# A change to a kernel

A Trainium2 kernel in raw Bass for eight cores. Each change is traced through the code before it is run; then its result is given, and at the end why.

## The inputs

From the reference program:

~~~python
kernel_name = 'mk_sandwich_d1_jaxref_1024_ee7b4f'
~~~

The reference program's inputs, by name, type and shape, before any split over the cores:

~~~text
L0_attn_x: float32 [8, 2048, 1024]
L0_attn_wq: float32 [1024, 1024]
L0_attn_wk: float32 [1024, 1024]
L0_attn_wv: float32 [1024, 1024]
L0_attn_wgq: float32 [1024, 512]
L0_attn_wgk: float32 [1024, 512]
L0_attn_wgv: float32 [1024, 512]
L0_attn_r_out_w: float32 [512, 1024]
L0_attn_gate_local_w: float32 [16, 64]
L0_attn_gate_remote_w: float32 [16, 64]
L0_attn_w_out: float32 [1024, 1024]
L0_ffn_packed_weight: int32 [262144]
L0_ffn_weight_scale: float32 [1]
L0_ffn_bias: float32 [1024]
~~~

## The kernel

This version passes the check below. Parts that the changes do not touch are left out, as marked.

~~~python
import contextlib
import numpy as np
import concourse.bass as bass
import concourse.mybir as mybir
from concourse.bass_utils import run_bass_kernel_spmd
from concourse.alu_op_type import AluOpType as OP
F32 = mybir.dt.float32
BF16 = mybir.dt.bfloat16
I32 = mybir.dt.int32
AF = mybir.ActivationFunctionType
AX = mybir.AxisListType.X
S = 2048
D = 1024
NT = 16
ND = 4
NSLOT = NT * ND
NEG = -1.0e30
MAGIC = 12582912.0
NUNIT = 24
def projection(i):
    return i if i < 8 else i + 4
class Count:
    def __init__(self, sem):
        self.sem = sem
        self.n = 0
    def inc(self, instr):
        self.n += 1
        instr.then_inc(self.sem, 1)
        return self.n
def build_program():
    nc = bass.Bass("TRN2", target_bir_lowering=False, detect_race_conditions=False)
    def hbm_in(name, shape, dt=F32):
        return nc.dram_tensor(name, shape, dt, kind="ExternalInput").ap()
# ... lines 34 to 51 left out
    y_h = nc.dram_tensor("y", [S, D], F32, kind="ExternalOutput").ap()
    def scratch(name, shape):
        return nc.dram_tensor(name, shape, F32, kind="Internal").ap()
# ... lines 55 to 61 left out
    sb = lambda name, shape, dt=F32: es.enter_context(nc.sbuf_tensor(name, shape, dt))
    sem = lambda name: es.enter_context(nc.semaphore(name))
    def generation(*tensors):
        with contextlib.ExitStack() as g:
            return [g.enter_context(nc.sbuf_tensor(*t)) for t in tensors]
    def region(name, size, *generations):
        out = [generation(*g) for g in generations]
        sb(name, [128, size])
        return out
    with es:
# ... lines 72 to 92 left out
        k_ring, v_ring, q_ring = (kr0, kr1, kr2, kr3), (vr0, vr1, vr2, vr3), (qr0, qr1)
        v_diff, Pb, PT, P2 = (vd0, vd1), (Pb0, Pb1), (PTa, PTb), (P2a, P2b)
# ... lines 95 to 132 left out
        xs, mix, remg, z = (xs0, xs1), (mx0, mx1), (rm0, rm1), (z0, z1)
# ... lines 134 to 138 left out
        ppS = es.enter_context(nc.psum_tensor("ppS", [128, 4, 512], F32))
        psum = [ppS[:, i] for i in range(4)]
        psum += [es.enter_context(nc.psum_tensor(f"pp{i}", [128, 512], F32))[:] for i in range(4, 8)]
# ... lines 142 to 173 left out
        p_sc, p_pt, p_pv, p_w = sem("p_sc"), sem("p_pt"), sem("p_pv"), sem("p_w")
# ... lines 175 to 188 left out
        v_nm, v_p2, v_r, v_mix = sem("v_nm"), sem("v_p2"), sem("v_r"), sem("v_mix")
# ... lines 190 to 194 left out
        def width(bk):
            return 64 * (bk + 1)
        def off(bk):
            return 32 if bk < 7 else 0
        def chunks(bk):
            return [min(128, width(bk) - 128 * c) for c in range((bk + 2) // 2)]
        def sync_program(E):
            def load_x(t):
                if t >= 4:
                    E.wait_ge(v_h, t - 3)
                E.dma_start(out=x_ring[t % 4][:], in_=x_h[128 * t:128 * (t + 1), :]
                            ).then_inc(d_x[t % 4], 16)
            def load_w(i, right):
                m, slot = i % 4, i % 2
                if i >= 2:
                    E.wait_ge(p_3 if right else p_2, projection(i - 2) + 1)
                    E.wait_ge(g_t, 4 * (i - 2) + 4)
                    if i < 6:
                        E.wait_ge(v_gr2 if right else v_gl, i - 1)
                E.dma_start(out=w_raw[slot][:, 2 * right:2 * right + 2],
                            in_=(wk_h if i // 4 % 2 else wq_h)[m][:, 2 * right:2 * right + 2
                                                                   ].rearrange(
                                "p c (k n) -> p c k n", n=128)
                            ).then_inc((d_wr if right else d_wl)[slot], 16)
            def load_vB(n, t):
                E.dma_start(out=t[:], in_=wv_h[n]).then_inc(d_vB[n], 16)
# ... lines 221 to 277 left out
            def load_pk(i):
                if i:
                    E.wait_ge(v_pk, 4 * i)
                E.dma_start(out=pk0[:], in_=packed_h[:, 2 * i:2 * i + 2]).then_inc(d_pk, 16)
# ... lines 282 to 288 left out
            def load_wout(k):
                if k == 0:
                    E.wait_ge(p_m, 8)
                E.dma_start(out=(wo_b if k >= 4 else wo_a)[:, k % 4], in_=wout_h[:, k]
                            ).then_inc(d_wo, 16)
            def load_k(T):
                E.dma_start(out=k_ring[T % 4][:], in_=k_d[T]).then_inc(d_k[T % 4], 16)
            def load_v(T):
                E.dma_start(out=v_ring[T % 4][:], in_=v_d[T]).then_inc(d_v[T % 4], 16)
            def load_q(T):
                E.dma_start(out=q_ring[T % 2][:], in_=q_d[T]).then_inc(d_q[T % 2], 16)
            def load_rem(T):
                E.dma_start(out=remg[T % 2][:], in_=rem_d[T]).then_inc(d_rm[T % 2], 16)
            def load_xs(T):
                E.dma_start(out=xs[T % 2][:], in_=x_h[128 * T:128 * (T + 1), :]
                            ).then_inc(d_xs[T % 2], 16)
            def store_rem(bk):
                for mp in range(4):
                    n = 4 * bk + mp
                    E.wait_ge(v_rm, n + 1)
                    E.dma_start(out=rem_d[2 * bk:2 * bk + 2, :, 256 * mp:256 * (mp + 1)
                                          ].rearrange("t p n -> p t n"),
                                in_=rst[n % 2][:]).then_inc(d_rs[n % 2], 16)
            def spread_gates(bk):
                E.wait_ge(a_grT, 2 * bk + 2)
                E.dma_start(out=gr_d[2 * bk:2 * bk + 2].rearrange("t h n -> h t n"),
                            in_=grT[bk % 2][:]).then_inc(d_gr[bk % 2], 16)
                E.wait_ge(d_gr[bk % 2], 16 * (bk // 2 + 1))
                if bk >= 2:
                    E.wait_ge(v_rm, 4 * (bk - 1))
                for hp in range(2):
                    E.dma_start(out=grb[bk % 2][64 * hp:64 * hp + 64],
                                in_=bass.AP(gr_d.tensor, 4096 * bk + 1024 * hp,
                                            [[0, 64], [2048, 2], [1, 1024]])
                                ).then_inc(d_grb[bk % 2], 16)
# ... lines 324 to 344 left out
                    load_q(1)
            E.wait_ge(p_lsc, 16)
            for i in range(2):
                E.wait_ge(d_rs[i], 16 * 4)
            load_rem(0)
            load_rem(1)
            store_rem(6)
            store_rem(7)
            for i in range(2):
                E.wait_ge(d_rs[i], 16 * 16)
            E.wait_ge(p_r, 32)
            load_xs(0)
            load_xs(1)
            def store_y(f):
                E.wait_ge(g_y, f + 1)
                E.dma_start(out=y_h[128 * f:128 * (f + 1), :], in_=yo[f % 2][:]
                            ).then_inc(d_y[f % 2], 16)
            for T in range(2, NT):
                E.wait_ge(p_sc, 4 * ND * (T - 1))
                if T >= 3:
                    load_k(T)
                load_q(T)
                if T >= 3:
                    E.wait_ge(p_pv, ND * (T - 1))
                    if T >= 4:
                        E.wait_ge(g_vd, T - 3)
                    load_v(T)
                E.wait_ge(v_mix, 2 * (T - 1))
                load_rem(T)
                if T >= 3:
                    E.wait_ge(v_y1, T - 2)
                    load_xs(T - 1)
                if T >= 6:
                    store_y(T - 6)
            for f in range(NT - 6, NT):
                if f == NT - 6:
                    E.wait_ge(v_y1, NT - 2)
                    load_xs(NT - 1)
                store_y(f)
            for i in range(2):
                E.wait_ge(d_y[i], 16 * 8)
        def tensor_program(E):
            def transpose_h(t):
                E.wait_ge(v_h, t + 1)
                if t:
                    E.wait_ge(a_hT, 2 * t)
                for half in range(2):
                    for r in range(4):
                        c = 4 * half + r
                        i = E.matmul(psum[6 + half][:, 128 * r:128 * (r + 1)],
                                     h_tm[t % 2][:, 128 * c:128 * (c + 1)], ident[:],
                                     is_transpose=True, start=True, stop=True)
                    i.then_inc(p_hT, 1)
            def factors(u, p):
                P, r = divmod(u, 12)
                block = lambda tb, kh: hfm[:, 2 * P + tb, 4 * kh:4 * kh + 4]
                a = {1: block(0, 0), 2: block(0, 1), 3: h_sum[3], 4: block(1, 1), 5: h_sum[0], 6: h_sum[1],
                     7: h_sum[2]}[p]
                if r >= 8:
                    return a, {1: vB11, 2: vB21, 3: vB22, 4: v_sum[3], 5: v_sum[0], 6: v_sum[1],
                               7: v_sum[2]}[p]
                raw, total = w_raw[r % 2], w_sum[r % 2]
                return a, {1: raw[:, 0], 2: raw[:, 1], 3: raw[:, 3], 4: total[:, 3],
                           5: total[:, 0], 6: total[:, 1], 7: total[:, 2]}[p]
            def wait_weights(u, p):
                P, r = divmod(u, 12)
                if p in (5, 6, 7, 3):
                    E.wait_ge({5: v_s1, 6: g_s2, 7: v_s3, 3: g_s4}[p], 4 * P + 4)
# ... lines 413 to 419 left out
                if p in (1, 2):
                    E.wait_ge(d_wl[i % 2], 16 * (i // 2 + 1))
                elif p == 3:
                    E.wait_ge(d_wr[i % 2], 16 * (i // 2 + 1))
                else:
                    E.wait_ge(g_t, 4 * i + {5: 1, 6: 2, 7: 3, 4: 4}[p])
            def product(u, p, bank, start, done):
# ... lines 427 to 429 left out
                for k in range(4):
                    if r >= 8:
                        j = r - 8
                        i = E.matmul(bank, a[:, k, 128 * j:128 * (j + 1)], b[:, k],
                                     start=start and k == 0, stop=(k == 3),
                                     skip_group_check=True)
                    else:
                        i = E.matmul(bank, b[:, k], a[:, k], start=start and k == 0,
                                     stop=(k == 3), skip_group_check=True)
                i.then_inc(done, 1)
            def piece(u, p, bank, j, done):
                a, b = factors(u, p)
                cols = slice(128 * j, 128 * (j + 1))
                for k in range(4):
                    i = E.matmul(bank[:, cols], b[:, k], a[:, k, cols], start=(j == 0 and k == 0),
                                 stop=(j == 3 and k == 3), skip_group_check=True)
                if j == 3:
                    i.then_inc(done, 1)
            def bank_x(u):
                return psum[(0, 1, 5)[u % 3]]
            def bank_y(u):
                return psum[2 + u % 2]
            def bank_z(u):
                return psum[3 if u == 1 else 4]
            def product_1(u):
                if u >= 3:
                    E.wait_ge(a_c21, u - 2)
                product(u, 1, bank_x(u), True, p_1)
            def product_2(u):
                E.wait_ge(v_c11, u)
                product(u, 2, bank_z(u), True, p_2)
            def product_3(u):
                E.wait_ge(v_c22, u + 1)
                product(u, 3, bank_y(u), False, p_3)
            def product_4(u):
                E.wait_ge(a_u3, u + 1)
                product(u, 4, bank_x(u), False, p_4)
            def product_5(u):
                if u >= 2:
                    E.wait_ge(v_c12, u - 1)
                elif u == 1:
                    E.wait_ge(v_c11, 2)
                product(u, 5, bank_y(u), True, p_5)
            def product_6(u):
                E.wait_ge(a_u1, u + 1)
                product(u, 6, bank_x(u), False, p_6)
            def product_7(u):
                E.wait_ge(a_u2, u + 1)
                product(u, 7, bank_x(u), False, p_7)
# ... lines 479 to 509 left out
            def latents():
                E.wait_ge(d_wg, 32)
                E.wait_ge(v_pool, 16)
                E.wait_ge(a_hT, 32)
                for bank, w in ((6, wgk_s), (7, wgv_s)):
                    for c in range(4):
                        for k in range(8):
                            i = E.matmul(psum[bank][:, 64 * c:64 * c + 64],
                                         w[:, k, 128 * c:128 * (c + 1)], pooled[:, k],
                                         start=(k == 0), stop=(k == 7))
                    i.then_inc(p_gkv, 1)
            def fold():
                E.wait_ge(d_wm, 32)
                E.wait_ge(a_gkv, 4)
                for ib in range(8):
                    if ib >= 2:
                        E.wait_ge(a_m, ib - 1)
                    for c in range(4):
                        i = E.matmul(psum[6 + ib % 2][:, 128 * c:128 * (c + 1)],
                                     wgqT_s[:, c, 128 * ib:128 * (ib + 1)], gkbd[:, c],
                                     start=True, stop=True)
                    i.then_inc(p_m, 1)
            def folded_values(c):
                for half in range(2):
                    n = 2 * c + half
                    if n == 0:
                        E.wait_ge(a_gkv, 4)
                    if n >= 2:
                        E.wait_ge(a_gp, n - 1)
                    E.matmul(psum[6 + n % 2], gvbd[:, c], rout_s[:, c, 512 * half:512 * (half + 1)],
                             start=True, stop=True).then_inc(p_gp, 1)
            for n in range(NUNIT):
                step(n)
# ... lines 543 to 564 left out
            def transpose_latents(t):
                bk = t // 2
                E.wait_ge(v_lp, t + 1)
                if t:
                    E.wait_ge(a_lpT, t)
                for c, rows in enumerate(chunks(bk)):
                    i = E.matmul(psum[5][0:rows, 128 * c:128 * (c + 1)],
                                 lp[t % 2][:, 128 * c:128 * c + rows], ident[:],
                                 is_transpose=True, start=True, stop=True)
                i.then_inc(p_lpT, 1)
                E.wait_ge(v_gr, t + 1)
                if t:
                    E.wait_ge(a_grT, t)
                E.matmul(psum[3][0:16, 0:128], gr_tm[:], ident[:],
                         is_transpose=True, start=True, stop=True).then_inc(p_grT, 1)
            def remote(bk, mp):
                n = 4 * bk + mp
# ... lines 582 to 585 left out
                bank = psum[6 + n % 2]
                rows = chunks(bk)
                for ml in range(2):
                    out = bank[:].rearrange("p (t m n) -> p t m n", t=2, m=2)[:, :, ml]
                    for c, r in enumerate(rows):
                        m = 2 * mp + ml
                        i = E.matmul(out, Gp[0:r, c, 128 * m:128 * (m + 1)], lpT[bk % 2][0:r, c],
                                     start=(c == 0), stop=(c == len(rows) - 1))
                i.then_inc(p_r, 1)
            E.wait_ge(a_m, 8)
# ... lines 596 to 615 left out
            def scores(d):
                t, q = divmod(d, ND)
                if d:
                    E.wait_ge(a_exp, 4 * d)
                else:
                    E.wait_ge(a_gp, 8)
                    E.wait_ge(a_grT, NT)
                if q == 0:
                    E.wait_ge(d_q[t % 2], 16 * (t // 2 + 1))
                    E.wait_ge(d_k[t % 4], 16 * (t // 4 + 1))
                for pair in range(2):
                    for s in range(max(0, 2 - t), 3):
                        for hi in range(2):
                            rows = slice(64 * hi, 64 * hi + 64)
                            p = 2 * q + pair
                            for half in range(2):
                                part = slice(64 * half, 64 * half + 64)
                                a, b = (64 if s == 0 and half else 0), (64 if s == 2 and not half else 128)
                                i = E.matmul(ppS[part, 2 * pair + hi, 128 * s + a:128 * s + b],
                                             q_ring[t % 2][rows, p, part],
                                             k_ring[(t - 2 + s) % 4][rows, p, a:b],
                                             start=True, stop=True,
                                             tile_position=(64 * hi, 64 * half))
                            if s == 2:
                                i.then_inc(p_sc, 1)
            def transpose_p(d, pair):
                t = d // ND
                E.wait_ge(g_sc, 2 * d + pair + 1)
                if d or pair:
                    E.wait_ge(a_pt, 2 * d + pair)
                else:
                    E.wait_ge(v_ls, NT)
                for hi in range(2):
                    for s in range(0 if t else 1, 2):
                        i = E.matmul(psum[4][:, 256 * hi + 128 * s:256 * hi + 128 * (s + 1)],
                                     Pb[d % 2][:, 2 * pair + hi, 128 * s:128 * (s + 1)], ident[:],
                                     is_transpose=True, start=True, stop=True)
                i.then_inc(p_pt, 1)
            def values(d):
                t, q = divmod(d, ND)
                E.wait_ge(a_pt, 2 * d + 2)
                if q == 0:
                    E.wait_ge(d_v[t % 4], 16 * (t // 4 + 1))
                    if t >= 2:
                        E.wait_ge(g_vd, t - 1)
                if d == 0:
                    E.wait_ge(a_lpT, NT)
                elif d % 2 == 0:
                    E.wait_ge(v_mix, d // 2)
                for pair in range(2):
                    p = 2 * q + pair
                    if t >= 2:
                        E.wait_ge(v_p2, 2 * (d - 2 * ND) + pair + 1)
                    for term in range(max(0, 1 - t), 3 if t >= 2 else 2):
                        for hi in range(2):
                            v = (v_ring[(t - 1) % 4], v_ring[(t - 2 if t >= 2 else t) % 4],
                                 v_diff[t % 2])[term]
                            probs = P2[pair][:, hi] if term == 2 else PT[pair][:, hi, term]
                            i = E.matmul(psum[5][64 * hi:64 * hi + 64,
                                                 128 * (p % 4):128 * (p % 4) + 128],
                                         v[:, 128 * p + 64 * hi:128 * p + 64 * hi + 64], probs,
                                         start=(term == max(0, 1 - t)),
                                         stop=(term == (2 if t >= 2 else 1)),
                                         tile_position=(0, 64 * hi))
                i.then_inc(p_pv, 1)
            def out_proj(w, half, *ks):
                for k in ks:
                    if k == 0:
                        E.wait_ge(v_mix, 2 * w + 1)
                        if w or half:
                            E.wait_ge(a_ao, 2 * w + half)
                        else:
                            E.wait_ge(d_wo, 128)
                            E.wait_ge(v_rm, 32)
                    if k == 4:
                        E.wait_ge(v_mix, 2 * w + 2)
                    wo = (wo_b if k >= 4 else wo_a)[:, k % 4, 512 * half:512 * (half + 1)]
                    i = E.matmul(psum[6], mix[w % 2][:, k], wo, start=(k == 0), stop=(k == 7))
                    if k == 7:
                        i.then_inc(p_w, 1)
            def transpose_k(e, half):
                if half:
                    E.wait_ge(a_kT, 2 * e + 1)
                else:
                    E.wait_ge(v_k, e + 1)
                    if e:
                        E.wait_ge(v_z, 2 * e)
                for r in range(4):
                    c = 4 * half + r
                    i = E.matmul(psum[7][:, 128 * r:128 * (r + 1)], u[:, 128 * c:128 * (c + 1)],
                                 ident[:], is_transpose=True, start=True, stop=True)
                i.then_inc(p_kT, 1)
            def ffn(f, half):
                E.wait_ge(a_kT, 2 * f + 2)
                if half:
                    E.wait_ge(v_z, 2 * f + 1)
                if f == 0 and half == 0:
                    E.wait_ge(g_tern, 16)
                for ic in range(8):
                    i = E.matmul(psum[7], kT[:, ic], tern[:, ic, 512 * half:512 * (half + 1)],
                                 start=(ic == 0), stop=(ic == 7))
                i.then_inc(p_f, 1)
            for d in range(ND * (NT + 3)):
                t, q = divmod(d, ND)
                w, e, f = t - 1, t - 2, t - 3
                dense, first, second = 0 <= w < NT, 0 <= e < NT, 0 <= f
                if d < NSLOT:
                    scores(d)
                lo = 4 * (q % 2)
                if dense:
                    out_proj(w, q // 2, lo)
                if 1 <= d <= NSLOT:
                    transpose_p(d - 1, 0)
                if t == 0:
                    remote(6 + q // 2, 2 * (q % 2))
                if dense:
                    out_proj(w, q // 2, lo + 1, lo + 2)
                if 1 <= d <= NSLOT:
                    transpose_p(d - 1, 1)
                if t == 0:
                    remote(6 + q // 2, 2 * (q % 2) + 1)
                if dense:
                    out_proj(w, q // 2, lo + 3)
                if second and q == 0:
                    transpose_k(f, 1)
                if second and q in (1, 2):
                    ffn(f, q - 1)
                if first and q == 3:
                    transpose_k(e, 0)
                if 1 <= d <= NSLOT:
                    values(d - 1)
        def vector_program(E):
            step = Count(v_step)
            def chained(instr):
                E.wait_ge(v_step, step.inc(instr))
            def bn(c, src, half):
                return E.bn_stats(sm[:, c_st + 12 * c + 6 * half:c_st + 12 * c + 6 * half + 6],
                                  src[:, 512 * half:512 * (half + 1)])
            def aggregate(c):
                return E.bn_aggr(col(c_mv + 2 * c, 2), sm[:, c_st + 12 * c:c_st + 12 * c + 12])
# ... lines 756 to 760 left out
            def statistics(t):
                xr = x_ring[t % 4]
                E.wait_ge(d_x[t % 4], 16 * (t // 4 + 1))
                if t:
                    E.wait_ge(v_var1, t)
                bn(0, xr, 0)
                bn(0, xr, 1).then_inc(v_st1, 1)
            def variance(t):
                E.wait_ge(v_st1, t + 1)
                if t:
                    E.wait_ge(a_rs1, t)
                aggregate(0).then_inc(v_var1, 1)
            def normalise(t):
                E.wait_ge(a_rs1, t + 1)
                chained(E.scalar_tensor_tensor(col(c_nb), col(c_mv), -1.0, col(c_rs), OP.mult,
                                               OP.mult))
                if t >= 2:
                    E.wait_ge(p_hT, 2 * (t - 1))
                E.tensor_scalar(h_tm[t % 2][:], x_ring[t % 4][:], col(c_rs), col(c_nb), OP.mult,
                                OP.add).then_inc(v_h, 1)
            def ln1(t):
                statistics(t)
                variance(t)
                normalise(t)
            def pool(t):
                E.wait_ge(a_hT, 2 * t + 2)
                j = t % 4
                E.reduce_sum(pooled[:, :, 4 * t:4 * t + 4],
                             hfm[:, t // 4, :, 128 * j:128 * (j + 1)].rearrange(
                                 "p k (s q) -> p k s q", q=32), axis=AX).then_inc(v_pool, 1)
# ... lines 791 to 823 left out
            def scale(u):
                return 0.125 if u % 12 < 4 else 1.0
            def block_11(u):
                E.wait_ge(p_2, u + 1)
                E.wait_ge(a_u1, u + 1)
                if u:
                    E.wait_ge(d_st[0], 16 * u)
                E.scalar_tensor_tensor(stage[0][:], psum[3 if u == 1 else 4], scale(u), U1[:],
                                       OP.mult, OP.add).then_inc(v_c11, 1)
            def block_22(u):
                E.wait_ge(p_5, u + 1)
                E.wait_ge(a_u3, u + 1)
                if u:
                    E.wait_ge(d_st[2], 16 * u)
                E.scalar_tensor_tensor(stage[2][:], psum[2 + u % 2], scale(u), U3[:],
                                       OP.mult, OP.add).then_inc(v_c22, 1)
            def block_12(u):
                E.wait_ge(p_3, u + 1)
                E.wait_ge(a_u2, u + 1)
                if u:
                    E.wait_ge(d_st[3], 16 * u)
                E.scalar_tensor_tensor(stage[3][:], psum[2 + u % 2], scale(u), U2[:],
                                       OP.mult, OP.add).then_inc(v_c12, 1)
            statistics(0)
            for t in range(8):
# ... lines 849 to 892 left out
            def unpack(n):
                i, pos = divmod(n, 4)
                E.wait_ge(d_pk, 16 * (i + 1))
                if n:
                    E.wait_ge(g_pk, n)
                E.tensor_scalar(pk_t[:], pk0[:], 2 * pos, 3, OP.logical_shift_right, OP.bitwise_and
                                ).then_inc(v_pk, 1)
            E.wait_ge(p_3, NUNIT)
            E.tensor_copy(MW[:, :, 0:32], wg_s[:]).then_inc(v_wgc, 1)
            E.wait_ge(d_small, 80)
            chained(E.tensor_scalar(ws_col, ws_col, 1.0 / 127.0, None, OP.mult))
            def latent_shift(t):
                bk, b = t // 2, t % 2
# ... lines 906 to 910 left out
                seen = psum[4][:, o + w - 64:o + w]
                chained(E.tensor_tensor(seen, seen, lmask[:, b], OP.add))
                every = psum[4][:, o:o + w]
                chained(E.reduce_max(col(c_mx, 8), every.rearrange("p (n h) -> p h n", h=8), axis=AX))
                if t >= 2:
                    E.wait_ge(p_lpT, t - 1)
# ... lines 917 to 920 left out
            def latent_norm(t):
                bk, b = t // 2, t % 2
                w = width(bk)
                E.wait_ge(a_le, 2 * t + 2)
                chained(E.tensor_scalar(gtmp[:], gtmp[:], 1.0, None, OP.add))
                E.reciprocal(gl_s[:, t], gtmp[:, 16:32])
                if t:
                    E.wait_ge(p_grT, t)
                E.reciprocal(gr_tm[:], gtmp[:, 0:16]).then_inc(v_gr, 1)
                probs = lp[b][:, 0:w]
                chained(E.reduce_sum(col(c_sum, 8), probs.rearrange("p (n h) -> p h n", h=8), axis=AX))
                chained(E.reciprocal(col(c_sum, 8), col(c_sum, 8)))
                view = probs.rearrange("p (n h) -> p n h", h=8)
                E.tensor_tensor(view, view, bass.AP(sm, c_sum, [[128, 128], [0, w // 8], [1, 8]]),
                                OP.mult).then_inc(v_lp, 1)
            def gate_remote(bk, mp):
                n = 4 * bk + mp
                E.wait_ge(p_r, n + 1)
                if mp == 0:
                    E.wait_ge(d_grb[bk % 2], 32 * (bk // 2 + 1))
                if n >= 2:
                    E.wait_ge(d_rs[n % 2], 16 * (n // 2))
                E.tensor_tensor(rst[n % 2][:],
                                psum[6 + n % 2].rearrange("p (t n) -> p t n", t=2),
                                grb[bk % 2][:, :, 256 * mp:256 * (mp + 1)], OP.mult
                                ).then_inc(v_rm, 1)
            for t in range(NT):
                latent_shift(t)
                latent_norm(t)
                if t < 4:
                    unpack(t)
                elif t >= 6:
                    unpack(t - 2)
                if t == 5:
                    for mp in range(4):
                        gate_remote(0, mp)
                if t >= 6:
                    gate_remote((t - 4) // 2, 2 * (t % 2))
                    gate_remote((t - 4) // 2, 2 * (t % 2) + 1)
            def shift(d, pair):
                t = d // ND
                heads = ppS[:, 2 * pair:2 * pair + 2]
                every = bass.AP(upper, 0, [[128, 128], [0, 2], [1, 128]])
                oldest = heads[:, :, 0:128] if t >= 2 else bass.AP(sm, 88, [[128, 128], [0, 2],
                                                                            [0, 128]])
                E.wait_ge(p_sc, 4 * d + 2 * pair + 2)
                chained(E.copy_predicated(heads[:, :, 256:384], every, oldest))
                E.reduce_max(col(c_nm + 4 * (d % 2) + 2 * pair, 2),
                             heads[:, :, 128 if t else 256:384], axis=AX, negate=True
                             ).then_inc(v_nm, 1)
            def factor(d):
                t, q = divmod(d, ND)
                c = c_r + 4 * (d % 2)
                E.wait_ge(a_exp, 4 * d + 4)
                if d >= 2:
                    E.wait_ge(g_sc, 2 * d - 2)
                chained(E.reciprocal(col(c, 4), col(c_l + 4 * (d % 2), 4)))
                E.tensor_tensor(col(c, 4), col(c, 4), gl_s[:, t, 4 * q:4 * q + 4], OP.mult
                                ).then_inc(v_r, 1)
            def newest(d, pair):
                E.wait_ge(a_pt, 2 * d + pair + 1)
                E.wait_ge(p_pv, d)
                E.tensor_tensor(P2[pair][:], PT[pair][:, :, 1],
                                bass.AP(lower, 0, [[128, 128], [0, 2], [1, 128]]), OP.mult
                                ).then_inc(v_p2, 1)
            def mix_half(J):
                t, half = divmod(J, 2)
                E.wait_ge(p_pv, 2 * J + 2)
                if half == 0:
                    E.wait_ge(d_rm[t % 2], 16 * (t // 2 + 1))
                if t >= 2:
                    E.wait_ge(p_w, 2 * (t - 1))
                E.tensor_tensor(mix[t % 2][:, 4 * half:4 * half + 4].rearrange("p m n -> p (m n)"),
                                psum[5], remg[t % 2][:, 512 * half:512 * (half + 1)], OP.add
                                ).then_inc(v_mix, 1)
            def residual(e):
                E.wait_ge(a_rs2, e + 1)
                E.scalar_tensor_tensor(col(c_nb2 + e % 3), col(c_mv + 2), -1.0, col(c_rs + 1),
                                       OP.mult, OP.mult)
                if e >= 3:
                    E.wait_ge(g_y, e - 2)
                E.wait_ge(d_xs[e % 2], 16 * (e // 2 + 1))
                E.scalar_tensor_tensor(y1[e % 3][:], ao[e % 2][:], col(c_rs + 1), xs[e % 2][:],
                                       OP.mult, OP.add).then_inc(v_y1, 1)
            def centre(e):
                E.wait_ge(v_var3, e + 1)
                if e:
                    E.wait_ge(p_kT, 2 * e)
                chained(E.tensor_scalar(u[:], y1[e % 3][:], col(c_mv + 4), None, OP.subtract))
            def quantize(e):
                chained(E.reduce_max(col(c_amax), u[:], axis=AX, apply_absolute_value=True))
                E.wait_ge(a_rs3, e + 1)
                chained(E.tensor_scalar(col(c_d), col(c_amax), col(c_rs + 2), 1.0e-5, OP.mult,
                                        OP.max))
                chained(E.reciprocal(col(c_s), col(c_d)))
                chained(E.tensor_scalar(col(c_s), col(c_s), col(c_rs + 2), 127.0, OP.mult, OP.mult))
                E.tensor_scalar(u[:], u[:], col(c_s), MAGIC, OP.mult, OP.add).then_inc(v_k, 1)
                E.tensor_scalar(col(c_fsc + e % 2), col(c_d), ws_col, None, OP.mult)
            def ffn_out(f, half):
                hs = slice(512 * half, 512 * (half + 1))
                E.wait_ge(p_f, 2 * f + half + 1)
                if f >= 2:
                    E.wait_ge(a_n4, f - 1)
                E.scalar_tensor_tensor(z[f % 2][:, hs], psum[7], col(c_fsc + f % 2),
                                       bias_bc[:, hs], OP.mult, OP.add).then_inc(v_z, 1)
            for d in range(ND * (NT + 4)):
                t, q = divmod(d, ND)
                w, e, f, g = t - 1, t - 2, t - 3, t - 4
                dense, first, second, third = 0 <= w < NT, 0 <= e < NT, 0 <= f < NT, 0 <= g < NT
                if d % 2 and 3 <= d <= NSLOT + 1:
                    mix_half((d - 3) // 2)
                if d < NSLOT:
                    shift(d, 0)
                    shift(d, 1)
                if q == 0 and first:
                    E.wait_ge(a_ao, 2 * e + 2)
                    chained(bn(1, ao[e % 2], 1))
                    aggregate(1).then_inc(v_var2, 1)
                if q == 1 and third:
                    E.wait_ge(a_rs4, g + 1)
                    chained(E.scalar_tensor_tensor(col(c_t), col(c_mv + 6), -1.0, col(c_rs + 3),
                                                   OP.mult, OP.mult))
                    E.tensor_tensor(col(c_nb + 3), col(c_t), col(c_nb2 + g % 3), OP.add
                                    ).then_inc(v_nb4, 1)
                if q == 1 and first:
                    E.wait_ge(v_y1, e + 1)
                    bn(2, y1[e % 3], 0)
                if q == 2 and second:
                    ffn_out(f, 0)
                if q == 3 and second:
                    ffn_out(f, 1)
                if 2 * ND < d <= NSLOT:
                    newest(d - 1, 0)
                if d < NSLOT:
                    factor(d)
                if 2 * ND < d <= NSLOT:
                    newest(d - 1, 1)
                if q == 0 and first:
                    residual(e)
                if q == 1 and first:
                    chained(bn(2, y1[e % 3], 1))
                    aggregate(2).then_inc(v_var3, 1)
                    centre(e)
                if q == 2 and first:
                    quantize(e)
                if q == 3 and second:
                    E.wait_ge(v_z, 2 * f + 2)
                    bn(3, z[f % 2], 0)
                    chained(bn(3, z[f % 2], 1))
                    aggregate(3).then_inc(v_var4, 1)
                if q == 3 and dense:
# ... lines 1072 to 1078 left out
        def scalar_program(E):
            lns = Count(a_ln)
            def rsqrt(c, done):
                E.wait_ge(a_ln, lns.inc(E.activation(col(c_rs + c), col(c_mv + 2 * c + 1), AF.Ln,
                                                     bias=eps)))
                E.activation(col(c_rs + c), col(c_rs + c), AF.Exp, scale=-0.5).then_inc(done, 1)
            def rs1(t):
                E.wait_ge(v_var1, t + 1)
                if t:
                    E.wait_ge(v_h, t)
                rsqrt(0, a_rs1)
            def hT_out(t):
                for half in range(2):
                    E.wait_ge(p_hT, 2 * t + half + 1)
                    E.copy(hfm[:, t // 4, 4 * half:4 * half + 4, 128 * (t % 4):128 * (t % 4) + 128],
                           psum[6 + half][:].rearrange("p (k n) -> p k n", n=128)
                           ).then_inc(a_hT, 1)
            def scale(u):
                return 0.125 if u % 12 < 4 else 1.0
            def partial(u, out, done, taken, freed):
                E.wait_ge(done, u + 1)
                if u:
                    E.wait_ge(freed, u)
                E.activation(out[:], psum[(0, 1, 5)[u % 3]], AF.Copy, scale=scale(u)
                             ).then_inc(taken, 1)
            def block_21(u):
                E.wait_ge(p_4, u + 1)
                if u:
                    E.wait_ge(d_st[1], 16 * u)
                E.activation(stage[1][:], psum[(0, 1, 5)[u % 3]], AF.Copy, scale=scale(u)
                             ).then_inc(a_c21, 1)
            def store(u, n, done):
                P, r = divmod(u, 12)
                rows, half = int(n in (1, 2)), int(n in (2, 3))
                E.wait_ge(done, u + 1)
                if r >= 8:
                    out = v_d[8 * P + 4 * rows + r - 8, :, 512 * half:512 * (half + 1)]
                    src = stage[n][:]
                else:
                    tb = 2 * P + rows
                    out = (k_d if r >= 4 else q_d)[4 * tb:4 * tb + 4, :, 4 * half + r % 4
                                                   ].rearrange("t p n -> p t n")
                    src = stage[n][:].rearrange("p (t n) -> p t n", n=128)
                E.dma_start(out=out, in_=src).then_inc(d_st[n], 16)
            def latents_out():
                E.wait_ge(v_zero, 1)
                for j, dst in ((0, gkbd), (1, gvbd)):
                    E.wait_ge(p_gkv, j + 1)
                    for hp in range(2):
                        rows = slice(64 * hp, 64 * hp + 64)
                        E.activation(dst[rows, :, 64 * hp:64 * hp + 64],
                                     psum[6 + j][rows, 0:256].rearrange("p (c n) -> p c n", n=64),
                                     AF.Copy, scale=1.0 / 32.0).then_inc(a_gkv, 1)
# ... lines 1132 to 1168 left out
            def fold_out():
                for ib in range(8):
                    E.wait_ge(p_m, ib + 1)
                    E.copy(MW[:, ib, 32:544].rearrange("p (n h) -> p h n", h=8),
                           psum[6 + ib % 2][:].rearrange("p (h n) -> p h n", n=64)
                           ).then_inc(a_m, 1)
            def folded_values_out(c):
                for half in range(2):
                    n = 2 * c + half
                    E.wait_ge(p_gp, n + 1)
                    E.wait_ge(d_st[n % 4], 16 * (NUNIT + n // 4))
                    E.copy(stage[n % 4][:], psum[6 + n % 2]).then_inc(a_gp, 1)
                    E.wait_ge(a_gp, n + 1)
                    E.dma_start(out=g_d[2 * c:2 * c + 2, :, 512 * half:512 * (half + 1)
                                        ].rearrange("h n o -> (h n) o"), in_=stage[n % 4][:]
                                ).then_inc(d_st[n % 4], 16)
# ... lines 1185 to 1189 left out
            def latent_exp(t):
                w = width(t // 2)
                E.wait_ge(v_ls, t + 1)
                E.activation(gtmp[:], gtmp[:], AF.Exp, scale=-1.0).then_inc(a_le, 1)
                E.activation(lp[t % 2][:, 0:w], lp[t % 2][:, 0:w], AF.Exp, scale=0.125
                             ).then_inc(a_le, 1)
# ... lines 1196 to 1221 left out
            latents_T_out(NT - 1)
            def exps(d, pair):
                n = 256 if d >= ND else 128
                for hi in range(2):
                    j = 2 * pair + hi
                    E.wait_ge(v_nm, 2 * d + pair + 1)
                    if d >= 2:
                        E.wait_ge(p_pt, 2 * d - 2)
                    E.activation(Pb[d % 2][:, j, 256 - n:256], ppS[:, j, 384 - n:384],
                                 AF.Exp, bias=col(c_nm + 4 * (d % 2) + j),
                                 accum_out=col(c_l + 4 * (d % 2) + j)).then_inc(a_exp, 1)
            def p_out(d, pair):
                E.wait_ge(p_pt, 2 * d + pair + 1)
                if d:
                    E.wait_ge(p_pv, d)
                src = psum[4].rearrange("p (h s n) -> p h s n", s=2, n=128)
                if d >= ND:
                    E.copy(PT[pair][:], src).then_inc(a_pt, 1)
                else:
                    E.copy(PT[pair][:, :, 1], src[:, :, 1]).then_inc(a_pt, 1)
            def attn_out(w, half):
                E.wait_ge(p_w, 2 * w + half + 1)
                if w >= 2:
                    E.wait_ge(v_y1, w - 1)
                E.copy(ao[w % 2][:, 512 * half:512 * (half + 1)], psum[6]).then_inc(a_ao, 1)
            def kT_out(e, half):
                E.wait_ge(p_kT, 2 * e + half + 1)
                if e:
                    E.wait_ge(p_f, 2 * e)
                E.activation(kT[:, 4 * half:4 * half + 4],
                             psum[7].rearrange("p (c n) -> p c n", n=128), AF.Identity,
                             bias=unmagic).then_inc(a_kT, 1)
# ... lines 1254 to 1290 left out
        def gpsimd_program(E):
# ... lines 1292 to 1333 left out
            def unpack(n):
                i, pos = divmod(n, 4)
                out = tern[:, 2 * i:2 * i + 2, 256 * pos:256 * (pos + 1)]
                E.wait_ge(v_pk, n + 1)
                if n == 0:
                    E.wait_ge(p_3, NUNIT)
                E.tensor_copy(out, pk_t[:]).then_inc(g_pk, 1)
                E.wait_ge(g_pk, n + 1)
                E.tensor_scalar(out, out, 1.0, None, OP.subtract).then_inc(g_tern, 1)
# ... lines 1343 to 1356 left out
            for d in range(ND * (NT + 4)):
# ... lines 1358 to 1369 left out
                if q == 3 and 2 <= T < NT:
                    E.wait_ge(d_v[T % 4], 16 * (T // 4 + 1))
                    if T >= 4:
                        E.wait_ge(p_pv, ND * (T - 1))
                    E.tensor_tensor(v_diff[T % 2][:], v_ring[T % 4][:], v_ring[(T - 2) % 4][:],
                                    OP.subtract).then_inc(g_vd, 1)
# ... lines 1376 to 1381 left out
            def _(E):
                tensor_program(E)
            @block.vector
            def _(E):
                vector_program(E)
            @block.scalar
            def _(E):
                scalar_program(E)
            @block.gpsimd
            def _(E):
                gpsimd_program(E)
            @block.sync
            def _(E):
                sync_program(E)
    return nc
def _host_constants():
    ident = np.eye(128, dtype=np.float32)
    r = np.arange(128)[:, None]
    upper = (np.arange(128)[None, :] > r).astype(np.int32)
    lower = (r <= np.arange(128)[None, :]).astype(np.float32)
    n = np.repeat(np.arange(8), 8)[None, :]
    even = np.where(n <= r // 32, 0.0, NEG)
    odd = np.where(n <= 4 + r // 32, 0.0, NEG)
    return ident, upper, lower, np.concatenate([even, odd], axis=1).astype(np.float32)
# ... lines 1406 to 1411 left out
    def by_blocks(w):
        return np.ascontiguousarray(f32(w).reshape(2, 4, 128, 2, 4, 128).transpose(4, 2, 3, 0, 1, 5)
                                    ).reshape(4, 128, 4, 512)
    def by_row(w):
        k = w.shape[0] // 128
        return np.ascontiguousarray(f32(w).reshape(k, 128, w.shape[1]).transpose(1, 0, 2))
# ... lines 1418 to 1441 left out
~~~

## The check

Each version is built for the chip and then run in the instruction-level simulator with its race detector on. The run must end, and the outputs must be finite and agree with the reference within bounds. A version can fail by a data race, a semaphore race, a deadlock, NaN or inf, wrong values, a read of memory that it has not written, or a refusal by the build. The simulator fills memory that was never written with NaN and refuses most reads of bytes that still belong to an earlier tile.

## Change 1, to the kernel above

~~~diff
--- before.py
+++ after.py
@@ -369,7 +369,7 @@
                     if T >= 4:
                         E.wait_ge(g_vd, T - 3)
                     load_v(T)
-                E.wait_ge(v_mix, 2 * (T - 1))
+                E.wait_ge(v_mix, ND * (T - 1))
                 load_rem(T)
                 if T >= 3:
                     E.wait_ge(v_y1, T - 2)
@@ -660,35 +660,47 @@
                         E.wait_ge(g_vd, t - 1)
                 if d == 0:
                     E.wait_ge(a_lpT, NT)
-                elif d % 2 == 0:
-                    E.wait_ge(v_mix, d // 2)
+                else:
+                    E.wait_ge(v_mix, d)
+                middle, newer, older = (v_ring[(t - 1) % 4], v_ring[t % 4], v_ring[(t - 2) % 4])
+                both, lo, hi_q = (0, 128), (0, 64), (64, 128)
+                first = [] if t == 0 else [(middle, 0, both)]
+                if t < 2:
+                    terms = [first + [(newer, 1, both)]] * 2
+                else:
+                    terms = [first + [(older, 1, lo), (newer, 1, hi_q), (v_diff[t % 2], 2, lo)],
+                             first + [(older, 1, both), (v_diff[t % 2], 2, hi_q)]]
                 for pair in range(2):
                     p = 2 * q + pair
-                    if t >= 2:
-                        E.wait_ge(v_p2, 2 * (d - 2 * ND) + pair + 1)
-                    for term in range(max(0, 1 - t), 3 if t >= 2 else 2):
-                        for hi in range(2):
-                            v = (v_ring[(t - 1) % 4], v_ring[(t - 2 if t >= 2 else t) % 4],
-                                 v_diff[t % 2])[term]
-                            probs = P2[pair][:, hi] if term == 2 else PT[pair][:, hi, term]
-                            i = E.matmul(psum[5][64 * hi:64 * hi + 64,
-                                                 128 * (p % 4):128 * (p % 4) + 128],
-                                         v[:, 128 * p + 64 * hi:128 * p + 64 * hi + 64], probs,
-                                         start=(term == max(0, 1 - t)),
-                                         stop=(term == (2 if t >= 2 else 1)),
-                                         tile_position=(0, 64 * hi))
+                    for n in range(4):
+                        if n == 2 and t >= 2:
+                            E.wait_ge(v_p2, 2 * (d - 2 * ND) + pair + 1)
+                        for part in range(2):
+                            if n >= len(terms[part]):
+                                continue
+                            v, which, (a, b) = terms[part][n]
+                            rows = slice(64 * part, 64 * part + 64)
+                            base = 256 * part + 128 * pair
+                            for hi in range(2):
+                                probs = P2[pair][rows, hi, a:b] if which == 2 else PT[pair][rows, hi,
+                                                                                           which, a:b]
+                                i = E.matmul(psum[5][64 * hi:64 * hi + 64, base + a:base + b],
+                                             v[rows, 128 * p + 64 * hi:128 * p + 64 * hi + 64], probs,
+                                             start=(n == 0), stop=(n == len(terms[part]) - 1),
+                                             skip_group_check=True,
+                                             tile_position=(64 * part, 64 * hi))
                 i.then_inc(p_pv, 1)
             def out_proj(w, half, *ks):
                 for k in ks:
                     if k == 0:
-                        E.wait_ge(v_mix, 2 * w + 1)
+                        E.wait_ge(v_mix, 4 * w + 2)
                         if w or half:
                             E.wait_ge(a_ao, 2 * w + half)
                         else:
                             E.wait_ge(d_wo, 128)
                             E.wait_ge(v_rm, 32)
                     if k == 4:
-                        E.wait_ge(v_mix, 2 * w + 2)
+                        E.wait_ge(v_mix, 4 * w + 4)
                     wo = (wo_b if k >= 4 else wo_a)[:, k % 4, 512 * half:512 * (half + 1)]
                     i = E.matmul(psum[6], mix[w % 2][:, k], wo, start=(k == 0), stop=(k == 7))
                     if k == 7:
@@ -983,16 +995,17 @@
                 E.tensor_tensor(P2[pair][:], PT[pair][:, :, 1],
                                 bass.AP(lower, 0, [[128, 128], [0, 2], [1, 128]]), OP.mult
                                 ).then_inc(v_p2, 1)
-            def mix_half(J):
-                t, half = divmod(J, 2)
-                E.wait_ge(p_pv, 2 * J + 2)
-                if half == 0:
+            def mix_slot(d):
+                t, q = divmod(d, ND)
+                E.wait_ge(p_pv, d + 1)
+                if q == 0:
                     E.wait_ge(d_rm[t % 2], 16 * (t // 2 + 1))
                 if t >= 2:
                     E.wait_ge(p_w, 2 * (t - 1))
-                E.tensor_tensor(mix[t % 2][:, 4 * half:4 * half + 4].rearrange("p m n -> p (m n)"),
-                                psum[5], remg[t % 2][:, 512 * half:512 * (half + 1)], OP.add
-                                ).then_inc(v_mix, 1)
+                out = mix[t % 2][:, 2 * q:2 * q + 2].rearrange("p m n -> p (m n)")
+                chained(E.tensor_tensor(out, psum[5][:, 0:256], remg[t % 2][:, 256 * q:256 * (q + 1)],
+                                        OP.add))
+                E.tensor_tensor(out, psum[5][:, 256:512], out, OP.add).then_inc(v_mix, 1)
             def residual(e):
                 E.wait_ge(a_rs2, e + 1)
                 E.scalar_tensor_tensor(col(c_nb2 + e % 3), col(c_mv + 2), -1.0, col(c_rs + 1),
@@ -1027,8 +1040,8 @@
                 t, q = divmod(d, ND)
                 w, e, f, g = t - 1, t - 2, t - 3, t - 4
                 dense, first, second, third = 0 <= w < NT, 0 <= e < NT, 0 <= f < NT, 0 <= g < NT
-                if d % 2 and 3 <= d <= NSLOT + 1:
-                    mix_half((d - 3) // 2)
+                if 2 <= d <= NSLOT + 1:
+                    mix_slot(d - 2)
                 if d < NSLOT:
                     shift(d, 0)
                     shift(d, 1)
~~~

### Trace

1. The hunks, in order.
   - `sync_program`: the wait before `load_rem(T)` goes from `v_mix >= 2*(T-1)` to `ND*(T-1)`; buffer `remg[T % 2]`.
   - `values`: the `v_mix` wait becomes `d` for every d > 0. The contraction is split into two 64-row halves, `tile_position=(64 * part, 64 * hi)`. Output goes to `psum[5]` at `256*part + 128*pair`. The wait on `v_p2` moves to n == 2, and `v_ring[t % 4]` becomes a direct operand for t >= 2.
   - `out_proj`: waits become `4*w+2` and `4*w+4`.
   - `mix_half` becomes `mix_slot`: two adds per slot, one `v_mix` increment per slot.
   - Vector loop: `mix_slot(d - 2)` for every d from 2 to 65.

2. `remg`. `load_rem(T)` overwrites the buffer that tile T-2 used, whose slots are 4(T-2) to 4(T-2)+3. Each `mix_slot` increments once, so their completion is `v_mix = 4(T-1)`. For T=2 that is 4, for T=9 it is 32, for T=15 it is 56, each equal to `ND*(T-1)`. The second add does not read `remg`, and the first precedes the increment through `chained`. This one closes.

3. Could the new counts deadlock? `values(d-1)` in tensor iteration d wants `v_mix >= d-1`, so `mix_slot(d-2)` must be done. That runs at the head of vector iteration d and wants `p_pv >= d-1`, met by `values(d-2)` in tensor iteration d-1. For d=2: `values(1)` wants 1, `mix_slot(0)` wants `p_pv >= 1`. For d=64: `values(63)` wants 63, `mix_slot(62)` wants 63. `mix_slot(63)` runs at d=65 and wants 64, which `values(63)` gives. `out_proj(w, 0, 0)` at d=4w+4 wants slots up to 4w+1, mixed at vector iteration 4w+3. k=4 at d=4w+5 wants 4w+4, from `mix_slot(4w+3)` at the head of vector iteration 4w+5, needing `p_pv = 4w+4` from tensor iteration 4w+4. No printed cycle remains.

4. `mix_slot` operands. Slot q writes mix columns 2q and 2q+1, and pairs sit at 0 and 128 in each 256-column half, so 256 columns match `remg[:, 256q:256(q+1)]`. Each add has one PSUM input; VectorE may take one. The second add reads `out` from the first, ordered by `chained`. Tile reuse of `mix` is held by `p_w >= 2*(t-1)`. The geometry is legal.

5. Are the moved reads written? For t >= 2, `newer` is `v_ring[t % 4]`, loaded by `load_v(t)`; `values` at q == 0 waits `d_v[t % 4]` for that load. The slot is reused by `load_v(t+4)`, which waits `p_pv >= 4(t+3)`. `older` and `v_diff` stay covered by the existing `d_v` and `g_vd` waits.
   At t=0 only `PT[..., 1]` is read, which `p_out` writes. P2 is read at n == 2 in part 1 and n == 3 in part 0, both after the `v_p2` wait. P2's reuse is held by `newest` waiting `p_pv >= d`. Reads are initialised.

6. Is the split of the masks algebraically right? `lower` is `r <= column`. For key rows 0 to 63 and queries 64 to 127 it is all ones, so older plus diff equals newer there: `(newer, 1, hi_q)` is right. For rows 64 to 127 and queries 0 to 63 it is zero, so only older is needed. Diff in the remaining quarters completes it. The intended sums are correct.

7. Accumulation bits, traced with t=0, d=0, pair=0. The only term is n=0, with start and stop both true. Part 0 writes columns 0 to 127 at hi 0 and hi 1. Part 1 writes 256 to 383, also with start. Each start clears bits over the bank but leaves data; no later matmul adds to those columns. At pair 1 the starts again clear bits only. The values at t=0 survive.

8. Now t=1, d=4, pair=0. Both parts have terms `(middle, 0)` and `(newer, 1)`. Issue order is:
   - n=0 part 0, hi 0 and 1: `start=(n == 0)` true, columns 0 to 127, bits set.
   - n=0 part 1, hi 0 and 1: start true, columns 256 to 383, same bank, same partitions 0-63 and 64-127.
   - n=1 part 0: start false, columns 0 to 127.
   - n=1 part 1: start false, columns 256 to 383.

   Does the second start spare part 0's bits? The Trainium skill's PSUM page says a first matmul clears the whole 2 KiB bank on the quadrants it writes, so two groups open in one bank and quadrant cannot both use it. `psum[5]` is one bank of 512 fp32 columns. Part 1's start at hi=0 clears quadrants 0 and 1, and at hi=1 quadrants 2 and 3, including columns 0 to 127. At n=1 part 0 meets clear bits and overwrites, so its `middle` contribution is lost. Part 1's own bits were set after the last clear, so it accumulates properly.

9. A middle trip, t=8, pair=1. Part 0 writes 128 to 255 and part 1 writes 384 to 511. Part 1's start again clears part 0's bits. Part 0 at n=1 overwrites columns 128 to 191 with `older`, at n=2 overwrites 192 to 255 with `newer`, and at n=3 adds diff onto 128 to 191. The middle tile's keys 0 to 63 drop out for all queries. The last trip, t=15, does the same. `skip_group_check=True` only appears as a flag on the calls and changes no start value.
   So every tile from 1 to 15 loses one half-block of value contributions from every head. Softmax was normalised over all keys, so this is a finite but large error in `mix`.

10. Row tiles in one bank. Part 0 uses array rows 0-63 and part 1 rows 64-127, both writing `psum[5]` at partitions 64*hi. Is something ordering them? Only the tensor queue. The skill's PSUM page says different row tiles may not access one bank at the same time and that software must synchronise them; the tensor page says such matmuls overlap. In `scores`, each `hi`, which is the row tile, owns bank `2 * pair + hi`, so that case is separated. In `values` it is not. This is a genuine bank hazard from d=0. Its report depends on overlap of two matmuls on one engine, whereas those matmuls start and finish in program order.

11. Remaining places: the left-out parts of `gpsimd_program` may use `v_mix`; that is not guessed at. The vector reads of `psum[5]` are ordered against `values` by `p_pv` and `v_mix`.

12. Ranking. The lost bits in step 8 happen in every schedule, since the tensor queue issues them in that order. The row-tile collision in step 10 is met earlier in time but depends on overlap and on its being caught as a conflict. No hang or unwritten read was found. The forecast is finite wrong values in the output, with a PSUM bank conflict as the chief alternative.

Verdict before the run: it gives wrong values (chance of passing: 4 in 100).

### Result

The version failed with a data race.

~~~text
PsumBankConflict: PSUM bank conflict (core 0): PE WRITE(pp5) and the earlier PE WRITE(pp5) both use PSUM bank 5, partitions 0-31, and nothing orders them: the earlier instruction is PE instruction #1301 and engine PE is only synchronized with PE instructions through #1292. PSUM collision: two Tensor Engine matmuls from different row tiles (stationary operands at SBUF partitions 0 and 64, tiling mode 64x64) write the same PSUM bank quadrant (partitions 0-63 and 0-63) without ordering. The PE array runs different row tiles of one tiling mode concurrently; on trn2 this is NRT error 1004 (PSUM_COLLISION) at 4 or more fp32 columns per matmul and silently wrong sums at 1-2 columns.
Prior Instruction I-1952 :  PE Matmult out=[dt.float32@pp5_set:[[512, 64], [1, 128]]] in=[dt.float32@PTa_set+128:[[512, 64], [1, 128]], dt.float32@vring0_set:[[1024, 64], [1, 64]]] start_tensor_calc=True stop_tensor_calc=True tile_size=(64, 64) tile_position=(0, 0) 
Current Instruction I-1954 :  PE Matmult out=[dt.float32@pp5_set+256:[[512, 64], [1, 128]]] in=[dt.float32@PTa_set+32896:[[512, 64], [1, 128]], dt.float32@vring0_set+65536:[[1024, 64], [1, 64]]] start_tensor_calc=True stop_tensor_calc=True tile_size=(64, 64) tile_position=(64, 0) 
~~~

## Why change 1 failed

Another version passed the same check. Against the failing version:

~~~diff
--- before.py
+++ after.py
@@ -641,6 +641,8 @@
             def transpose_p(d, pair):
                 t = d // ND
                 E.wait_ge(g_sc, 2 * d + pair + 1)
+                if pair == 0 and d:
+                    E.wait_ge(v_mix, d)
                 if d or pair:
                     E.wait_ge(a_pt, 2 * d + pair)
                 else:
@@ -680,11 +682,11 @@
                                 continue
                             v, which, (a, b) = terms[part][n]
                             rows = slice(64 * part, 64 * part + 64)
-                            base = 256 * part + 128 * pair
+                            base = 128 * pair
                             for hi in range(2):
                                 probs = P2[pair][rows, hi, a:b] if which == 2 else PT[pair][rows, hi,
                                                                                            which, a:b]
-                                i = E.matmul(psum[5][64 * hi:64 * hi + 64, base + a:base + b],
+                                i = E.matmul(psum[5 - part][64 * hi:64 * hi + 64, base + a:base + b],
                                              v[rows, 128 * p + 64 * hi:128 * p + 64 * hi + 64], probs,
                                              start=(n == 0), stop=(n == len(terms[part]) - 1),
                                              skip_group_check=True,
@@ -1005,7 +1007,7 @@
                 out = mix[t % 2][:, 2 * q:2 * q + 2].rearrange("p m n -> p (m n)")
                 chained(E.tensor_tensor(out, psum[5][:, 0:256], remg[t % 2][:, 256 * q:256 * (q + 1)],
                                         OP.add))
-                E.tensor_tensor(out, psum[5][:, 256:512], out, OP.add).then_inc(v_mix, 1)
+                E.tensor_tensor(out, psum[4][:, 0:256], out, OP.add).then_inc(v_mix, 1)
             def residual(e):
                 E.wait_ge(a_rs2, e + 1)
                 E.scalar_tensor_tensor(col(c_nb2 + e % 3), col(c_mv + 2), -1.0, col(c_rs + 1),
~~~

`values` now splits each contraction by key rows: `rows = slice(64 * part, 64 * part + 64)` with `tile_position=(64 * part, 64 * hi)`. So part 0 and part 1 are different row tiles, and both write `psum[5]`, at `base = 256 * part + 128 * pair`. Disjoint columns do not help.

At t=0 the only term is n=0, issued part 0 hi 0, part 0 hi 1, part 1 hi 0. The message names the first and third: I-1952 at (0, 0) writes `pp5` column 0, I-1954 at (64, 0) writes column 256, same partitions. No wait stands between them.

The deciding rule is on the Trainium skill's PSUM page and in the message: different row tiles may not write one bank and quadrant together, and software must keep them apart. In the kernel before the change, `tile_position=(0, 64 * hi)` with full-depth contraction left one row tile.

The repair's `psum[5 - part]` gives each row tile its own bank, and the second add reads `psum[4][:, 0:256]`. That cures it. Bank 4 also receives the `transpose_p` output, hence the added `v_mix` wait before the next slot's transposes.

A chip would be harmed too: the message gives error 1004 at 4 or more columns, and these matmuls write 128 or 64.

The trace in hindsight. Step 12 went wrong. Step 10 had the exact fault, "a genuine bank hazard from d=0", but step 12 put it behind the lost bits because it "depends on overlap and on its being caught". An unordered pair is what the race detector reports, so step 10's "Its report depends on overlap" was false as well; the code prints no wait between part 0 and part 1 at n=0. Step 10's remark that the matmuls start and finish in program order was no protection: the skill page singles out row tiles as the exception needing software. Being met at d=0, before the t=1 slots of step 8, it had to rank first.

Step 8's second fault follows from the skill's rule on `first_mm`, but was not run, since the simulator stopped earlier. The passing version does not have it: the parts no longer share a bank, and each part's start precedes its own later terms. Within a bank, pair 1's start follows pair 0's completed groups.

Step 9's summary "one half-block" is right for t of 1 and above: part 0 loses keys 0 to 63 of `middle`.

To carry over. When a change splits a matmul's contraction across row positions of the array, check that each row tile writes its own PSUM bank or quadrant, or that a wait or an explicit drain stands between them, since disjoint columns and the tensor queue's order do not separate them. A hazard nothing orders, met in the first slot, ranks above a wrong sum that starts later.
